# Routing-weight sum broadcast rebuilt: a small transpose, a block mask and one K=8 matmul replace the diagonal matrices, with changes in the order of work on PE, ACT, DVE and Pool

A Trainium2 kernel in raw Bass, reviewed for correctness before it was run.

## The reference

~~~python
import numpy as np
import jax
import jax.numpy as jnp
def _softmax(x, axis=-1):
    return jax.nn.softmax(x, axis=axis)
def _gelu(x):
    return jax.nn.gelu(x, approximate=True)
def _silu(x):
    return jax.nn.silu(x)
def _sigmoid(x):
    return jax.nn.sigmoid(x)
def _layernorm(x, axis=-1, eps=1e-05):
    m = jnp.mean(x, axis=axis, keepdims=True)
    v = jnp.var(x, axis=axis, keepdims=True)
    return (x - m) / jnp.sqrt(v + eps)
def _scatter_add(tgt, idx, src, axis=0):
    return tgt.at[idx].add(src)
def _segment_sum(src, seg, n):
    return jax.ops.segment_sum(src, seg, n)
kernel_name = 'mk_adaln_ffn_d2_seqx_r8_d0916f'
def setup_inputs(seed: int=0):
    np.random.seed(seed)
    _w = jnp.asarray
    def _rec_inputs():
        import jax
        import jax.numpy as jnp
        _rk = jax.random.key(seed)
        x = -0.000125 + 0.9999 * jax.random.normal(jax.random.fold_in(_rk, 1), (32, 32, 512), jnp.float32)
        _lenS = 32 - jax.random.randint(jax.random.fold_in(_rk, 7), (32,), 0, max(1, 32 // 4) + 1, jnp.int32)
        _lenS2 = 32 - jax.random.randint(jax.random.fold_in(_rk, 8), (32,), 0, max(1, 32 // 4) + 1, jnp.int32)
        cond_128 = 0.0061147 + 1.02565 * jax.random.normal(jax.random.fold_in(_rk, 11), (32, 128), jnp.float32)
        fside_S_0 = -0.022604 + 0.987366 * jax.random.normal(jax.random.fold_in(_rk, 12), (32,), jnp.float32)
        return (x, cond_128, fside_S_0)
    x, cond_128, fside_S_0 = _rec_inputs()
    def _L0_cond_setup():
        import jax, jax.numpy as jnp
        import numpy as np
        from jax import lax
        N, C_IN, L = (32, 32, 512)
        C_OUT, K, GROUPS = (32, 9, 4)
        C_DIM, PAD, STRIDE = (128, 4, 1)
        key = jax.random.key(seed)
        k1, k2, k3, k4, k5 = jax.random.split(key, 5)
        x = jax.random.normal(k1, (N, C_IN, L), dtype=jnp.float32)
        c = jax.random.normal(k2, (N, C_DIM), dtype=jnp.float32)
        weight = jax.random.normal(k3, (C_OUT, C_IN // GROUPS, K), dtype=jnp.float32)
        c_weight = jax.random.normal(k4, (C_OUT, C_DIM), dtype=jnp.float32)
        bias = jax.random.normal(k5, (C_OUT,), dtype=jnp.float32)
        return {'x': x, 'c': c, 'weight': weight, 'c_weight': c_weight, 'bias': bias}
    _L0_cond_all = _L0_cond_setup()
    _L0_cond_in = {k: v for k, v in _L0_cond_all.items() if k in ('weight', 'c_weight')}
    del _L0_cond_all
    def _L0_ffn_setup():
        import jax, jax.numpy as jnp
        import numpy as np
        HID, INT, LAT, NE, K = (512, 1024, 256, 8, 2)
        LN_EPS = 1e-05
        def _layernorm(x, gamma, beta):
            mu = jnp.mean(x, axis=-1, keepdims=True)
            var = jnp.var(x, axis=-1, keepdims=True)
            return (x - mu) * jax.lax.rsqrt(var + LN_EPS) * gamma + beta
        key = jax.random.key(seed)
        ks = jax.random.split(key, 8)
        s = lambda d: 1.0 / np.sqrt(d)
        return {'hidden_states': jax.random.normal(ks[0], (4, 256, HID), jnp.float32), 'gate_w': jax.random.normal(ks[1], (HID, NE), jnp.float32) * s(HID), 'up_w': jax.random.normal(ks[2], (HID, INT), jnp.float32) * s(HID), 'down_w': jax.random.normal(ks[3], (INT, HID), jnp.float32) * s(INT), 'fc1_w': jax.random.normal(ks[4], (HID, LAT), jnp.float32) * s(HID), 'fc2_w': jax.random.normal(ks[5], (LAT, HID), jnp.float32) * s(LAT), 'expert_w': jax.random.normal(ks[6], (LAT, LAT), jnp.float32), 'ln_gamma': jnp.ones((HID,), jnp.float32), 'ln_beta': jnp.zeros((HID,), jnp.float32)}
    _L0_ffn_all = _L0_ffn_setup()
    _L0_ffn_in = {k: v for k, v in _L0_ffn_all.items() if k in ('gate_w', 'up_w', 'down_w', 'fc1_w', 'fc2_w', 'expert_w', 'ln_gamma', 'ln_beta')}
    del _L0_ffn_all
    def _L1_cond_setup():
        import jax, jax.numpy as jnp
        import numpy as np
        K = 8
        T = 1.0
        D_EMBD = 128
        IN_C = 32
        OUT_C = 32
        BS = 32
        H = 512
        HID = 128
        key = jax.random.key(seed)
        ks = jax.random.split(key, 10)
        s = lambda fan_in: 1.0 / np.sqrt(fan_in)
        return {'x': jax.random.normal(ks[0], (BS, IN_C, H), dtype=jnp.float32), 'embedding': jax.random.normal(ks[1], (BS, D_EMBD), dtype=jnp.float32), 'W0': jax.random.normal(ks[2], (D_EMBD, HID), dtype=jnp.float32) * s(D_EMBD), 'b0': jnp.zeros((HID,), dtype=jnp.float32), 'W1': jax.random.normal(ks[3], (HID, HID), dtype=jnp.float32) * s(HID), 'b1': jnp.zeros((HID,), dtype=jnp.float32), 'W2': jax.random.normal(ks[4], (HID, K), dtype=jnp.float32) * s(HID), 'b2': jnp.zeros((K,), dtype=jnp.float32), 'weight': jax.random.normal(ks[5], (K, OUT_C, IN_C, 1), dtype=jnp.float32) * s(IN_C), 'bias_k': jax.random.normal(ks[6], (K, OUT_C), dtype=jnp.float32) * 0.1}
    _L1_cond_all = _L1_cond_setup()
    _L1_cond_in = {k: v for k, v in _L1_cond_all.items() if k in ('W0', 'b0', 'W1', 'b1', 'W2', 'b2', 'weight', 'bias_k')}
    del _L1_cond_all
    def _L1_ffn_setup():
        import jax, jax.numpy as jnp
        import numpy as np
        import math
        E, DK, R = (8, 32, 16)
        SCALING = 16.0 / 16.0
        key = jax.random.key(seed)
        ks = jax.random.split(key, 7)
        Bt, S, Din, Dout = (4, 256, 512, 512)
        x = jax.random.normal(ks[0], (Bt, S, Din), jnp.float32)
        W = jax.random.normal(ks[1], (Dout, Din), jnp.float32) * 0.02
        b = jnp.zeros((Dout,), jnp.float32)
        Wq = jax.random.normal(ks[2], (E * DK, Din), jnp.float32) * 0.02
        Wk = jax.random.normal(ks[3], (E * DK, Din), jnp.float32) * 0.02
        A = jax.random.normal(ks[4], (E, R, Din), jnp.float32) * 0.02
        Bm = jax.random.normal(ks[5], (E, Dout, R), jnp.float32) * 0.02
        return {'x': x, 'W': W, 'b': b, 'Wq': Wq, 'Wk': Wk, 'A': A, 'Bm': Bm}
    _L1_ffn_all = _L1_ffn_setup()
    _L1_ffn_in = {k: v for k, v in _L1_ffn_all.items() if k in ('W', 'b', 'Wq', 'Wk', 'A', 'Bm')}
    del _L1_ffn_all
    return {'x': x, 'cond_128': cond_128, 'fside_S_0': fside_S_0, 'L0_cond_weight': _L0_cond_in['weight'], 'L0_cond_c_weight': _L0_cond_in['c_weight'], 'L0_ffn_gate_w': _L0_ffn_in['gate_w'], 'L0_ffn_up_w': _L0_ffn_in['up_w'], 'L0_ffn_down_w': _L0_ffn_in['down_w'], 'L0_ffn_fc1_w': _L0_ffn_in['fc1_w'], 'L0_ffn_fc2_w': _L0_ffn_in['fc2_w'], 'L0_ffn_expert_w': _L0_ffn_in['expert_w'], 'L0_ffn_ln_gamma': _L0_ffn_in['ln_gamma'], 'L0_ffn_ln_beta': _L0_ffn_in['ln_beta'], 'L1_cond_W0': _L1_cond_in['W0'], 'L1_cond_b0': _L1_cond_in['b0'], 'L1_cond_W1': _L1_cond_in['W1'], 'L1_cond_b1': _L1_cond_in['b1'], 'L1_cond_W2': _L1_cond_in['W2'], 'L1_cond_b2': _L1_cond_in['b2'], 'L1_cond_weight': _L1_cond_in['weight'], 'L1_cond_bias_k': _L1_cond_in['bias_k'], 'L1_ffn_W': _L1_ffn_in['W'], 'L1_ffn_b': _L1_ffn_in['b'], 'L1_ffn_Wq': _L1_ffn_in['Wq'], 'L1_ffn_Wk': _L1_ffn_in['Wk'], 'L1_ffn_A': _L1_ffn_in['A'], 'L1_ffn_Bm': _L1_ffn_in['Bm']}
def reference(x, cond_128, fside_S_0, L0_cond_weight, L0_cond_c_weight, L0_ffn_gate_w, L0_ffn_up_w, L0_ffn_down_w, L0_ffn_fc1_w, L0_ffn_fc2_w, L0_ffn_expert_w, L0_ffn_ln_gamma, L0_ffn_ln_beta, L1_cond_W0, L1_cond_b0, L1_cond_W1, L1_cond_b1, L1_cond_W2, L1_cond_b2, L1_cond_weight, L1_cond_bias_k, L1_ffn_W, L1_ffn_b, L1_ffn_Wq, L1_ffn_Wk, L1_ffn_A, L1_ffn_Bm):
    import jax
    import jax.numpy as jnp
    def _L0_cond_ref(x, c, weight, c_weight, bias):
        import jax, jax.numpy as jnp
        import numpy as np
        from jax import lax
        N, C_IN, L = (32, 32, 512)
        C_OUT, K, GROUPS = (32, 9, 4)
        C_DIM, PAD, STRIDE = (128, 4, 1)
        out = lax.conv_general_dilated(x, weight, window_strides=(STRIDE,), padding=[(PAD, PAD)], dimension_numbers=('NCH', 'OIH', 'NCH'), feature_group_count=GROUPS)
        ctx = jnp.einsum('nd,od->no', c, c_weight)
        out = out + ctx[:, :, None] + bias[None, :, None]
        return out
    def _L0_ffn_ref(hidden_states, gate_w, up_w, down_w, fc1_w, fc2_w, expert_w, ln_gamma, ln_beta):
        import jax, jax.numpy as jnp
        import numpy as np
        HID, INT, LAT, NE, K = (512, 1024, 256, 8, 2)
        LN_EPS = 1e-05
        def _layernorm(x, gamma, beta):
            mu = jnp.mean(x, axis=-1, keepdims=True)
            var = jnp.var(x, axis=-1, keepdims=True)
            return (x - mu) * jax.lax.rsqrt(var + LN_EPS) * gamma + beta
        logits = jnp.einsum('bsh,he->bse', hidden_states, gate_w)
        routing_weights, selected_experts = jax.lax.top_k(logits, K)
        h = jax.nn.relu(jnp.einsum('bsh,hi->bsi', hidden_states, up_w)) ** 2
        shared_out = jnp.einsum('bsi,ih->bsh', h, down_w)
        x_latent = jnp.einsum('bsh,hl->bsl', hidden_states, fc1_w)
        expert_out = jnp.einsum('bsl,lm->bsm', x_latent, expert_w)
        moe_out = expert_out * jnp.sum(routing_weights, axis=-1, keepdims=True)
        routed_out = jnp.einsum('bsl,lh->bsh', moe_out, fc2_w)
        return _layernorm(shared_out + routed_out, ln_gamma, ln_beta)
    def _L1_cond_ref(x, embedding, W0, b0, W1, b1, W2, b2, weight, bias_k):
        import jax, jax.numpy as jnp
        import numpy as np
        K = 8
        T = 1.0
        D_EMBD = 128
        IN_C = 32
        OUT_C = 32
        BS = 32
        H = 512
        HID = 128
        h = jax.nn.gelu(embedding @ W0 + b0, approximate=False)
        h = jax.nn.gelu(h @ W1 + b1, approximate=False)
        att = jax.nn.softmax((h @ W2 + b2) / T, axis=-1)
        agg_w = jnp.einsum('bk,koi->boi', att, weight[..., 0])
        agg_b = att @ bias_k
        out = jnp.einsum('boi,bih->boh', agg_w, x) + agg_b[:, :, None]
        return out
    def _L1_ffn_ref(x, W, b, Wq, Wk, A, Bm):
        import jax, jax.numpy as jnp
        import numpy as np
        import math
        E, DK, R = (8, 32, 16)
        SCALING = 16.0 / 16.0
        Bt, S, Din = x.shape
        result = jnp.einsum('bsi,oi->bso', x, W) + b
        q = jnp.einsum('bsi,ni->bsn', x, Wq).reshape(Bt, S, E, DK)
        k = jnp.einsum('bsi,ni->bsn', x, Wk).reshape(Bt, S, E, DK)
        scores = jnp.einsum('bsed,bsed->bse', q, k) / math.sqrt(DK)
        w = jax.nn.softmax(scores, axis=-1)
        h = jnp.einsum('bsi,eri->bser', x, A)
        combined = jnp.einsum('bse,bser,eor->bso', w, h, Bm) * SCALING
        return result + combined
    x = x + _L0_ffn_ref(_L0_cond_ref(x, cond_128, L0_cond_weight, L0_cond_c_weight, fside_S_0), L0_ffn_gate_w, L0_ffn_up_w, L0_ffn_down_w, L0_ffn_fc1_w, L0_ffn_fc2_w, L0_ffn_expert_w, L0_ffn_ln_gamma, L0_ffn_ln_beta)
    x = x + _L1_ffn_ref(_L1_cond_ref(x, cond_128, L1_cond_W0, L1_cond_b0, L1_cond_W1, L1_cond_b1, L1_cond_W2, L1_cond_b2, L1_cond_weight, L1_cond_bias_k), L1_ffn_W, L1_ffn_b, L1_ffn_Wq, L1_ffn_Wk, L1_ffn_A, L1_ffn_Bm)
    return x
_drawn_inputs = setup_inputs
def setup_inputs(seed=0):
    import zlib
    import numpy as np
    out = dict(_drawn_inputs(seed))
    spreads = {'L0_ffn_ln_gamma': (1.0, 0.2),
     'L0_ffn_ln_beta': (0.0, 0.1),
     'L1_cond_b0': (0.0, 0.8),
     'L1_cond_b1': (0.0, 0.8),
     'L1_cond_b2': (0.0, 0.623),
     'L1_ffn_b': (0.0, 0.1)}
    factors = {'L1_cond_bias_k': 5.069,
     'L1_ffn_Wq': 8.0,
     'L1_ffn_Wk': 8.0,
     'L1_ffn_A': 8.0,
     'L1_ffn_Bm': 8.0}
    for name, (base, spread) in spreads.items():
        noise = np.random.default_rng([zlib.crc32(name.encode()), seed]).standard_normal(out[name].shape)
        drawn = base * np.exp(spread * noise) if base else spread * noise
        out[name] = jnp.asarray(drawn.astype(out[name].dtype))
    for name, factor in factors.items():
        out[name] = (out[name] * factor).astype(out[name].dtype)
    return out
~~~

## The kernel before

This version passed the check below.

Parts that the change does not touch are left out, as marked.

~~~python
import math
from contextlib import ExitStack
import concourse.bass as bass
from concourse import mybir
F32 = mybir.dt.float32
F32R = mybir.dt.float32r
ALU = mybir.AluOpType
ACT = mybir.ActivationFunctionType
AX_X = mybir.AxisListType.X
P = 128
BANK = 512
def bass_adaln_ffn(
    nc: bass.Bass,
    x: bass.AP,
    cond_128: bass.AP,
    fside_S_0: bass.AP,
    L0_cond_weight: bass.AP,
    L0_cond_c_weight: bass.AP,
    L0_ffn_gate_w: bass.AP,
    L0_ffn_up_w: bass.AP,
    L0_ffn_down_w: bass.AP,
    L0_ffn_fc1_w: bass.AP,
# ... lines 23 to 41 left out
):
    N, C, L = x.shape
    CD = cond_128.shape[1]
    INT = L0_ffn_up_w.shape[1]
    LAT = L0_ffn_fc1_w.shape[1]
    NE = L0_ffn_gate_w.shape[1]
    KT = L0_cond_weight.shape[2]
    CG = L0_cond_weight.shape[1]
    KE, CHID = L1_cond_W2.shape[1], L1_cond_W0.shape[1]
    E, R, _ = L1_ffn_A.shape
    DK = L1_ffn_Wq.shape[0] // E
    EPS = 1e-5
    SPT = P // C
    TILES = N // SPT
    HALVES = 2
    TPH = TILES // HALVES
    NPH = N // HALVES
    TOKH = TPH * P
    PH = L // P
    IC = INT // P
    LC = LAT // P
    G = C // CG
    QW = E * DK
    HH = E * R // 2
    EH = E // 2
    QKW = QW + HH
    NWIN = 3
    XW = P + 2
    NR = 3
    SCALE = 1.0 / math.sqrt(DK)
# ... lines 72 to 74 left out
    with ExitStack() as ctx:
        def sb(name, shape, dt=F32, scope=ctx):
            return scope.enter_context(nc.sbuf_tensor(name, shape, dt))
        def sem(name):
            return ctx.enter_context(nc.semaphore(name))
        PS = ctx.enter_context(nc.psum_tensor("PS", [P, 8, BANK], F32))
        D = [PS[:, b, :] for b in range(4)]
        U = [PS[:, 4, :], PS[:, 5, :]]
        M = [PS[:, 6, :], PS[:, 7, :]]
        QK = [(U[0], U[1]), (M[0], M[1])]
# ... lines 85 to 87 left out
        X = sb("X", [P, TILES, L])
        XS = sb("XS", [P, NPH, XW])
# ... lines 90 to 97 left out
        ex_lo = sb("ex_lo", [P, LC, L], F32R)
        gate = sb("gate", [P, PH, NE])
        gate_hl = sb("gate_hl", [P, PH, P], F32R)
        logit = sb("logit", [P, TPH, NE])
        gamma = sb("gamma", [P, L])
        rowb = sb("rowb", [P, L])
        B0 = sb("B0", [P, N * C])
        B1 = sb("B1", [P, N * C])
        BD = sb("BD", [P, TILES, P])
        H_hi = sb("H_hi", [P, PH, TOKH], F32R)
        H_lo = sb("H_lo", [P, PH, TOKH], F32R)
        tf = sb("tf", [P, 2, PH, P])
        sbc = sb("sbc", [P, TOKH])
        top = sb("top", [P, TPH, 8])
        ssum = sb("ssum", [P, TPH])
        ssum_hi = sb("ssum_hi", [P, TPH], F32R)
        ssum_lo = sb("ssum_lo", [P, TPH], F32R)
        st6 = sb("st6", [P, 2, 6])
        mv = sb("mv", [P, TPH, 2])
        ve = sb("ve", [P, TPH])
        nhalf = sb("nhalf", [P, 1])
        rstd = sb("rstd", [P, TPH])
        qk_raw = sb("qk_raw", [P, PH, 2, QW])
        qs = sb("qs", [P, QW])
        pr = sb("pr", [P, QW])
        hw = sb("hw", [P, P])
        hwT_hi = sb("hwT_hi", [P, 2, P], F32R)
        hwT_lo = sb("hwT_lo", [P, 2, P], F32R)
        sm = sb("sm", [P, 2, 4, E])
        with ExitStack() as early:
            def se(name, shape):
                return sb(name, shape, F32, early)
# ... lines 130 to 146 left out
            att = se("att", [N, 4, KE])
            attT = se("attT", [KE, N])
            bk = se("bk", [KE, C])
        relu = sb("relu", [P, TOKH])
        ring = sb("ring", [P, NR - 1, 2, TOKH], F32R)
        with ExitStack() as later:
            wk = sb("wk", [KE, C, C], F32, later)
            prod1 = sb("prod1", [KE, N, C], F32, later)
            prod0 = sb("prod0", [CD, N, C], F32, later)
            agg = prod0[0:C]
        ring_last = sb("ring_last", [P, 2, TOKH], F32R)
        R_hi = [ring[:, 0, 0], ring[:, 1, 0], ring_last[:, 0]]
        R_lo = [ring[:, 0, 1], ring[:, 1, 1], ring_last[:, 1]]
        lat_hi = sb("lat_hi", [P, LC, TOKH], F32R)
        lat_lo = sb("lat_lo", [P, LC, TOKH], F32R)
        diag_hi, diag_lo = lat_hi[:, 0], lat_hi[:, 1]
        with ExitStack() as raw:
            up_raw = sb("up_raw", [P, PH, INT], F32, raw)
            dn_raw = sb("dn_raw", [P, IC, L], F32, raw)
            fc_raw = sb("fc_raw", [P, PH, LAT], F32, raw)
            fc2 = sb("fc2", [P, LC, L], F32, raw)
        qkT_hi = sb("qkT_hi", [P, PH, 2, QKW], F32R)
        qkT_lo = sb("qkT_lo", [P, PH, 2, QKW], F32R)
        wT_hi = sb("wT_hi", [P, PH, L], F32R)
        wT_lo = sb("wT_lo", [P, PH, L], F32R)
        bT_hi = sb("bT_hi", [P, L], F32R)
        bT_lo = sb("bT_lo", [P, L], F32R)
        w_raw = XS[:].rearrange("p n w -> p (n w)")[:, 0:PH * L].rearrange("p (c l) -> p c l", c=PH)
        tflat = tf[:].rearrange("p a b c -> p (a b c)")
        a_raw = tflat[:, 0:L].rearrange("p (c q) -> p c q", c=PH)
        b_raw = tflat[:, L:2 * L]
# ... lines 178 to 247 left out
        s_conv = sem("s_conv")
        s_tf = sem("s_tf")
        s_Hh = sem("s_Hh")
        s_H = sem("s_H")
        s_gatez = sem("s_gatez")
        s_gateh = sem("s_gateh")
        s_gate = sem("s_gate")
        s_logit = sem("s_logit")
        s_gT = sem("s_gT")
        s_gTs = sem("s_gTs")
        s_gp = sem("s_gp")
        s_top = sem("s_top")
        s_sum = sem("s_sum")
        s_sumh = sem("s_sumh")
        s_suml = sem("s_suml")
        s_diag = sem("s_diag")
        s_diagl = sem("s_diagl")
        s_sbp = sem("s_sbp")
        s_sb = sem("s_sb")
        s_latp = sem("s_latp")
        s_lats = sem("s_lats")
        s_lath = sem("s_lath")
        s_lat = sem("s_lat")
        s_upp = sem("s_upp")
        s_relu = sem("s_relu")
        s_sq = sem("s_sq")
        s_Rh = sem("s_Rh")
        s_R = sem("s_R")
        s_down = sem("s_down")
        s_ffn = sem("s_ffn")
        s_bn = sem("s_bn")
        s_mv = sem("s_mv")
# ... lines 280 to 306 left out
        NG = 2 * PH + 2
# ... lines 308 to 334 left out
        def mix_bank(T):
            return (M[T] if T < 2 else D[T % TPH]).rearrange("p (c t) -> p c t", c=PH)
        def bcast_mid(ap, n):
            return ap.unsqueeze(1).broadcast_to([ap.shape[0], n, *ap.shape[1:]])
        def down_done(eng, i):
# ... lines 340 to 344 left out
        XPARTS = [(0, 1), (1, 2), (2, TPH), (TPH, TILES)]
# ... lines 346 to 414 left out
        def _(pool):
            nc.gpsimd.memset(ident[:], 0.0).then_inc(s_ident, 1)
            nc.gpsimd.memset(wc_pad[:], 0.0).then_inc(s_zero, 1)
            pool.wait_ge(s_ident, 1)
            nc.gpsimd.affine_select(out=ident[:], in_=ident[:], compare_op=ALU.not_equal, fill=1.0, base=0,
                                    pattern=[[-1, P]], channel_multiplier=1).then_inc(s_ident, 1)
            nc.gpsimd.memset(gmask[:], 1.0).then_inc(s_gmask, 1)
            pool.wait_ge(s_gmask, 1)
            nc.gpsimd.affine_select(out=gmask[:], in_=gmask[:], compare_op=ALU.is_ge, fill=0.0, base=0,
                                    pattern=[[-CG, G]], channel_multiplier=1).then_inc(s_gmask, 1)
            pool.wait_ge(s_gmask, 2)
            nc.gpsimd.affine_select(out=gmask[:], in_=gmask[:], compare_op=ALU.is_ge, fill=0.0, base=CG - 1,
                                    pattern=[[CG, G]], channel_multiplier=-1).then_inc(s_gmask, 1)
            nc.gpsimd.memset(XS[:, :, 0:1], 0.0)
            nc.gpsimd.memset(XS[:, :, XW - 1:XW], 0.0).then_inc(s_zero, 1)
            pool.wait_ge(s_cT, 1)
            nc.gpsimd.tensor_tensor(prod0[:], bcast_mid(cwT[:], N), cT[:].unsqueeze(2).broadcast_to([CD, N, C]),
                                    ALU.mult).then_inc(s_prod0, 1)
            nc.gpsimd.memset(nhalf[:], -0.5)
            nc.gpsimd.memset(gate_hl[:].bitcast(mybir.dt.uint32), 0).then_inc(s_gatez, 1)
            nc.gpsimd.memset(BD[:], 0.0).then_inc(s_zero, 1)
            pool.wait_ge(s_fc2h, 1)
            nc.gpsimd.tensor_tensor(fc2_lo, fc2[:], fc2_hi.bitcast(F32), ALU.subtract).then_inc(s_fc2, 1)
            pool.wait_ge(s_fch, 1)
            nc.gpsimd.tensor_tensor(fc_lo[:], fc_raw[:], fc_hi[:].bitcast(F32), ALU.subtract).then_inc(s_fc, 1)
            def split_dn(c):
                pool.wait_ge(s_dnh, c + 1)
                nc.gpsimd.tensor_tensor(dn_lo[:, c, :], dn_raw[:, c, :], dn_hi[:, c, :].bitcast(F32),
                                        ALU.subtract).then_inc(s_dn, 1)
            split_dn(0)
            pool.wait_ge(s_zero, 3)
            pool.wait_ge(s_agg, 2)
            pool.wait_ge(s_dn, 1)
            for s in range(SPT):
                if s:
                    pool.wait_ge(s_BD, s)
                nc.gpsimd.tensor_copy(BD[C * s:C * (s + 1), :, C * s:C * (s + 1)],
                                      agg.rearrange("p o (t s) -> p s t o", s=SPT)[:, s]).then_inc(s_BD, 1)
            pool.wait_ge(s_BD, SPT)
            def add_beta(T):
                if T == 0:
                    pool.wait_ge(ld_gb, 32)
                if T % TPH == 0:
                    pool.wait_ge(xs_v, 3 + T // TPH)
                    pool.wait_ge(xs_a, 3 + T // TPH)
                nc.gpsimd.tensor_tensor(X[:, T, :], X[:, T, :], rowb[:], ALU.add).then_inc(s_xb, 1)
            def norm_scale(T):
                t = T % TPH
                pool.wait_ge(s_mv, T + 1)
                if T >= TPH:
                    pool.wait_ge(s_x1, T - TPH + 1)
                nc.gpsimd.tensor_scalar(ve[:, t:t + 1], mv[:, t, 1:2], EPS, 1.0, ALU.add, ALU.mult)\
                    .then_inc(s_ve, 1)
                pool.wait_ge(s_ve, T + 1)
                nc.gpsimd.tensor_tensor(rstd[:, t:t + 1], ve[:, t:t + 1], nhalf[:], ALU.pow).then_inc(s_rstd, 1)
            def add_bias(h):
                for t in range(TPH):
                    T = h * TPH + t
                    pool.wait_ge(s_yp, T + 1)
                    nc.gpsimd.tensor_tensor(X[:, T, :], X[:, T, :], rowb[:], ALU.add).then_inc(s_x1b, 1)
            def group_split(g):
                pool.wait_ge(s_wgh, g + 1)
                nc.gpsimd.tensor_tensor(wg_dst(g, False), wg_turned(g), wg_dst(g, True).bitcast(F32), ALU.subtract)\
                    .then_inc(s_wg, 1)
# ... lines 479 to 490 left out
            for T in range(TPH, TILES):
                norm_scale(T)
            pool.wait_ge(ld_b, 16)
            add_bias(0)
            add_bias(1)
        @block.scalar
        def _(act):
            act.dma_start(wc_nat[:], L0_cond_weight).then_inc(ld_wc, 16)
            act.dma_start(cw_nat[:], L0_cond_c_weight).then_inc(ld_c, 16)
            act.wait_ge(s_ones, 1)
            nc.scalar.activation(ones_r[:], ones[:], ACT.Copy).then_inc(s_ones, 1)
            def shift_copies(i):
                act.wait_ge(ld_x[i], 16)
                phase_copies(nc.scalar, *XPARTS[i]).then_inc(xs_a, 1)
            def split_up(c):
                act.wait_ge(ld_up[c // (IC // 2)], 16)
                nc.scalar.activation(up_hi[:, c], up_raw[:, :, c * P:(c + 1) * P], ACT.Copy).then_inc(s_uph, 1)
            def split_dn(c):
                act.wait_ge(ld_dn[c // (IC // 2)], 16)
                nc.scalar.activation(dn_hi[:, c, :], dn_raw[:, c, :], ACT.Copy).then_inc(s_dnh, 1)
            def split_H(T):
                t = T % TPH
                act.wait_ge(s_tf, T + 1)
                nc.scalar.activation(H_hi[:, :, t * P:(t + 1) * P], tf[:, T % 2], ACT.Copy).then_inc(s_Hh, 1)
            def up_relu(i):
                act.wait_ge(s_upp, i + 1)
                if i:
                    act.wait_ge(s_sq, i)
                nc.scalar.activation(relu[:], U[i % 2], ACT.Relu).then_inc(s_relu, 1)
            def up_split(i):
                act.wait_ge(s_sq, i + 1)
                if i >= NR:
                    down_done(act, i - NR)
                nc.scalar.activation(R_hi[i % NR], U[i % 2], ACT.Copy).then_inc(s_Rh, 1)
            def scale_rows(h):
                act.wait_ge(s_sbp, h + 1)
                nc.scalar.activation(sbc[:], M[0], ACT.Copy).then_inc(s_sb, 1)
            def diag_low(h):
                act.wait_ge(s_suml, h + 1)
                for t in range(TPH):
                    last = nc.scalar.activation(diag_lo[:, t * P:(t + 1) * P], ident[:], ACT.Copy,
                                                scale=ssum_lo[:, t:t + 1].bitcast(F32))
                last.then_inc(s_diagl, 1)
            def gate_copy(h):
                act.wait_ge(s_gT, h + 1)
                if h:
                    act.wait_ge(s_lats, LC)
                nc.scalar.activation(sbc[0:2 * NE, :], M[0][0:2 * NE, :], ACT.Copy).then_inc(s_gTs, 1)
            def lat_split(n):
                act.wait_ge(s_lats, n + 1)
                if n == 0:
                    act.wait_ge(s_BD, SPT)
                nc.scalar.activation(lat_hi[:, n % LC], M[(n + 1) % LC], ACT.Copy).then_inc(s_lath, 1)
            def group_split(g):
                act.wait_ge(s_wgt, g + 1)
                nc.scalar.activation(wg_dst(g, True), wg_turned(g), ACT.Copy).then_inc(s_wgh, 1)
            for i in range(3):
                shift_copies(i)
            act.wait_ge(s_prod0, 1)
            nc.scalar.activation(prod0_hi, prod0[:].rearrange("d n o -> d (n o)"), ACT.Copy).then_inc(s_prod0h, 1)
            act.wait_ge(s_exTp, 1)
            nc.scalar.activation(exT_hi.rearrange("p c m -> p (c m)"), M[1], ACT.Copy).then_inc(s_exTh, 1)
            act.wait_ge(ld_fc2, 16)
            nc.scalar.activation(fc2_hi, fc2[:], ACT.Copy).then_inc(s_fc2h, 1)
            act.wait_ge(ld_cond, 16 * 8)
            act.wait_ge(s_c1p, 1)
# ... lines 557 to 567 left out
            for i in range(LC):
                act.wait_ge(s_E2p, i + 1)
                nc.scalar.activation(ex_hi[:, i, :], D[i], ACT.Copy).then_inc(s_E2h, 1)
            act.wait_ge(s_aTp, 1)
            nc.scalar.activation(attT[:], M[0][0:KE, 0:N], ACT.Copy).then_inc(s_aT, 1)
            act.wait_ge(ld_gate, 16)
            act.wait_ge(s_gatez, 1)
            nc.scalar.activation(gate_hl[:, :, 0:NE], gate[:], ACT.Copy).then_inc(s_gateh, 1)
            act.wait_ge(ld_fc, 16)
            nc.scalar.activation(fc_hi[:], fc_raw[:], ACT.Copy).then_inc(s_fch, 1)
            split_up(2)
            split_up(3)
            split_up(4)
            act.wait_ge(s_prod1, 1)
            nc.scalar.activation(prod1_hi, prod1[:].rearrange("k n o -> k (n o)"), ACT.Copy).then_inc(s_prod1h, 1)
            def make_B1():
                for i in range(2):
                    act.wait_ge(s_B1p, i + 1)
                    nc.scalar.activation(B1[:, i * BANK:(i + 1) * BANK], D[2 + i], ACT.Copy).then_inc(s_B1, 1)
            for h in range(HALVES):
                i0 = h * IC
                if h:
                    for t in range(TPH):
                        split_H(TPH + t)
                up_relu(i0)
                if h == 0:
                    gate_copy(h)
                    up_split(i0)
                else:
                    up_split(i0)
                    gate_copy(h)
                up_relu(i0 + 1)
                if h == 0:
                    split_dn(0)
                diag_low(h)
                if h == 0:
                    make_B1()
                scale_rows(h)
                up_split(i0 + 1)
                if h == 0:
                    split_up(5)
                up_relu(i0 + 2)
                up_split(i0 + 2)
                for n in range(LC):
                    if h == 0:
                        split_dn(1 + n)
                        split_up(6 + n)
                    lat_split(h * LC + n)
                for c in range(3, IC):
                    if h == 0:
# ... lines 618 to 625 left out
            def y_split(T):
                t = T % TPH
                act.wait_ge(s_yb, T + 1)
                nc.scalar.activation(H_hi[:, :, t * P:(t + 1) * P],
                                     mix_bank(T), ACT.Copy).then_inc(s_Yh, 1)
            def q_copy(T):
                act.wait_ge(s_qkp, T + 1)
                if T:
                    act.wait_ge(s_pr, T)
                nc.scalar.activation(qs[:], QK[T % 2][0][:, 0:QW], ACT.Copy).then_inc(s_q, 1)
            def exp_scores(T):
                act.wait_ge(s_nmx, T + 1)
                nc.scalar.activation(sm[:, T % 2, 2, :], sm[:, T % 2, 0, :], ACT.Exp, scale=SCALE,
                                     bias=sm[:, T % 2, 1, 1:2], accum_out=sm[:, T % 2, 3, 0:1]).then_inc(s_e, 1)
            def hw_split(T):
                act.wait_ge(s_hwp, T + 1)
                if T >= 2:
                    act.wait_ge(s_res, T - 1)
                nc.scalar.activation(hwT_hi[:, T % 2], QK[T % 2][0][:, 0:P], ACT.Copy).then_inc(s_hwh, 1)
            y_split(0)
            y_split(1)
# ... lines 647 to 667 left out
        def _(dve):
# ... lines 669 to 671 left out
            def split_up(c):
                dve.wait_ge(s_uph, c + 1)
                nc.vector.tensor_tensor(up_lo[:, c], up_raw[:, :, c * P:(c + 1) * P], up_hi[:, c].bitcast(F32),
                                        ALU.subtract).then_inc(s_up, 1)
            def add_ctx(T):
                dve.wait_ge(s_conv, T + 1)
# ... lines 678 to 681 left out
                nc.vector.tensor_tensor(
                    tf[:, T % 2].rearrange("m p (n o) -> m n p o", o=C),
                    conv_bank(T).rearrange("m (n p o) -> m n p o", n=SPT, p=PH),
                    B0[:, T * P:(T + 1) * P].rearrange("m (n o) -> m n o", o=C).unsqueeze(2)
                    .broadcast_to([P, SPT, PH, C]), ALU.add).then_inc(s_tf, 1)
            def split_H(T):
                t = T % TPH
                dve.wait_ge(s_Hh, T + 1)
                hs = slice(t * P, (t + 1) * P)
                nc.vector.tensor_tensor(H_lo[:, :, hs], tf[:, T % 2], H_hi[:, :, hs].bitcast(F32),
                                        ALU.subtract).then_inc(s_H, 1)
            def gate_sum(h):
                dve.wait_ge(s_gp, h + 1)
                parts = M[1][:, 0:TPH * 2 * NE].rearrange("p (t v e) -> p t e v", t=TPH, v=2)
                nc.vector.reduce_sum(logit[:], parts, AX_X).then_inc(s_logit, 1)
                dve.wait_ge(s_logit, h + 1)
                for t in range(TPH):
                    last = nc.vector.max(top[:, t], logit[:, t])
                last.then_inc(s_top, 1)
                dve.wait_ge(s_top, h + 1)
                nc.vector.tensor_tensor(ssum[:].unsqueeze(2), top[:, :, 0:1], top[:, :, 1:2], ALU.add)\
                    .then_inc(s_sum, 1)
                dve.wait_ge(s_sum, h + 1)
                nc.vector.tensor_copy(ssum_hi[:], ssum[:]).then_inc(s_sumh, 1)
                dve.wait_ge(s_sumh, h + 1)
                nc.vector.tensor_tensor(ssum_lo[:], ssum[:], ssum_hi[:].bitcast(F32), ALU.subtract).then_inc(s_suml, 1)
                for t in range(TPH):
                    last = nc.vector.tensor_scalar(diag_hi[:, t * P:(t + 1) * P], ident[:],
                                                   ssum_hi[:, t:t + 1].bitcast(F32), None, ALU.mult)
                last.then_inc(s_diag, 1)
            def up_square(i):
                dve.wait_ge(s_relu, i + 1)
                nc.vector.tensor_tensor(U[i % 2], U[i % 2], relu[:], ALU.mult).then_inc(s_sq, 1)
            def up_split(i):
                dve.wait_ge(s_Rh, i + 1)
                nc.vector.tensor_tensor(R_lo[i % NR], U[i % 2], R_hi[i % NR].bitcast(F32),
                                        ALU.subtract).then_inc(s_R, 1)
            def lat_scale(n):
                dve.wait_ge(s_latp, n + 1)
                dve.wait_ge(s_sb, n // LC + 1)
                b = M[(n + 1) % LC]
                nc.vector.tensor_tensor(b, b, sbc[:], ALU.mult).then_inc(s_lats, 1)
            def lat_split(n):
                dve.wait_ge(s_lath, n + 1)
                nc.vector.tensor_tensor(lat_lo[:, n % LC], M[(n + 1) % LC], lat_hi[:, n % LC].bitcast(F32),
                                        ALU.subtract).then_inc(s_lat, 1)
            def turn_group(g):
                if g == 0:
# ... lines 730 to 742 left out
            def norm_stats(T):
# ... lines 744 to 752 left out
                nc.vector.scalar_tensor_tensor(D[T % TPH], D[T % TPH], mv[:, T % TPH, 0:1], gamma[:],
                                               ALU.subtract, ALU.mult).then_inc(s_cen, 1)
            def norm_apply(T):
                dve.wait_ge(s_rstd, T + 1)
                dve.wait_ge(s_cen, T + 1)
                dve.wait_ge(s_xb, T + 1)
                nc.vector.scalar_tensor_tensor(X[:, T, :], D[T % TPH], rstd[:, T % TPH:T % TPH + 1], X[:, T, :],
                                               ALU.mult, ALU.add).then_inc(s_x1, 1)
            nc.vector.memset(ones[:], 1.0).then_inc(s_ones, 1)
            dve.wait_ge(ld_wc, 16)
            dve.wait_ge(s_zero, 1)
            dve.wait_ge(s_gmask, 3)
            nc.vector.tensor_tensor(
                wc_pad[:, PH - 1:PH - 1 + KT, :].rearrange("p k (g i) -> p k g i", g=G),
                wc_nat[:].rearrange("p i k -> p k i").unsqueeze(2).broadcast_to([C, KT, G, CG]),
                gmask[:].unsqueeze(1).unsqueeze(3).broadcast_to([C, KT, G, CG]), ALU.mult).then_inc(s_wcp, 1)
            shift_copies(0)
            dve.wait_ge(s_wcT, 1)
# ... lines 771 to 777 left out
            nc.vector.tensor_tensor(prod0_lo, prod0[:].rearrange("d n o -> d (n o)"), prod0_hi.bitcast(F32),
                                    ALU.subtract).then_inc(s_prod0s, 1)
            dve.wait_ge(s_exTh, 1)
            nc.vector.tensor_tensor(exT_lo.rearrange("p c m -> p (c m)"), M[1],
                                    exT_hi.rearrange("p c m -> p (c m)").bitcast(F32), ALU.subtract).then_inc(s_exT, 1)
            dve.wait_ge(ld_fs, 16)
            for i in range(2):
# ... lines 785 to 799 left out
            dve.wait_ge(s_att, 2)
            nc.vector.tensor_scalar(att[:, 1, :], att[:, 0, :], att[:, 3, 1:2], None, ALU.subtract).then_inc(s_att, 1)
            add_ctx(3)
            split_H(2)
            dve.wait_ge(s_aexp, 1)
            nc.vector.reciprocal(att[:, 3, 2:3], att[:, 3, 0:1]).then_inc(s_att, 1)
            dve.wait_ge(s_att, 4)
            nc.vector.tensor_scalar(att[:, 0, :], att[:, 2, :], att[:, 3, 2:3], None, ALU.mult).then_inc(s_att, 1)
            split_H(3)
            dve.wait_ge(s_E2p, LC)
            for i in range(LC):
                dve.wait_ge(s_E2h, i + 1)
                nc.vector.tensor_tensor(ex_lo[:, i, :], D[i], ex_hi[:, i, :].bitcast(F32),
                                        ALU.subtract).then_inc(s_E2, 1)
            dve.wait_ge(s_gateh, 1)
            nc.vector.tensor_tensor(gate_hl[:, :, NE:2 * NE], gate[:], gate_hl[:, :, 0:NE].bitcast(F32),
                                    ALU.subtract).then_inc(s_gate, 1)
            dve.wait_ge(s_aT, 1)
            nc.vector.tensor_tensor(prod1[:], bcast_mid(bk[:], N), attT[:].unsqueeze(2).broadcast_to([KE, N, C]),
                                    ALU.mult).then_inc(s_prod1, 1)
            split_up(2)
            split_up(3)
            split_up(4)
            def split_prod1():
                dve.wait_ge(s_prod1h, 1)
                nc.vector.tensor_tensor(prod1_lo, prod1[:].rearrange("k n o -> k (n o)"), prod1_hi.bitcast(F32),
                                        ALU.subtract).then_inc(s_prod1s, 1)
            def turn_agg():
                dve.wait_ge(s_AGp, 1)
# ... lines 829 to 831 left out
            for h in range(HALVES):
# ... lines 833 to 841 left out
                    split_H(TPH)
                    for T in range(TPH + 1, TILES):
                        add_ctx(T)
                        split_H(T)
                    norm_stats(3)
                    norm_apply(3)
                up_square(i0)
                if h == 0:
                    split_prod1()
                up_split(i0)
                gate_sum(h)
                if h == 0:
                    turn_agg()
                up_square(i0 + 1)
                up_split(i0 + 1)
                if h == 0:
                    split_up(5)
                up_square(i0 + 2)
                up_split(i0 + 2)
                for n in range(LC):
                    if h == 0:
                        split_up(6 + n)
                    lat_scale(h * LC + n)
                    lat_split(h * LC + n)
                for c in range(3, IC):
                    up_square(i0 + c)
                    up_split(i0 + c)
                    if h == 0 and c == 3:
                        shift_copies(3)
                    for g in groups_after(h, c):
                        turn_group(g)
            def y_bias(T):
                dve.wait_ge(s_yp, T + 1)
                b = mix_bank(T)
                nc.vector.tensor_tensor(b, b, bcast_mid(B1[:, T * P:(T + 1) * P], PH), ALU.add).then_inc(s_yb, 1)
            def y_split(T):
                hs = slice(T % TPH * P, (T % TPH + 1) * P)
                dve.wait_ge(s_Yh, T + 1)
                nc.vector.tensor_tensor(H_lo[:, :, hs], mix_bank(T), H_hi[:, :, hs].bitcast(F32),
                                        ALU.subtract).then_inc(s_Y, 1)
            def scores(T):
                s = sm[:, T % 2]
                dve.wait_ge(s_q, T + 1)
                nc.vector.tensor_tensor(pr[:], QK[T % 2][1][:, 0:QW], qs[:], ALU.mult).then_inc(s_pr, 1)
                dve.wait_ge(s_pr, T + 1)
                nc.vector.reduce_sum(s[:, 0, :], pr[:].rearrange("p (e d) -> p e d", e=E), AX_X).then_inc(s_sc, 1)
                dve.wait_ge(s_sc, T + 1)
                nc.vector.reduce_max(s[:, 1, 0:1], s[:, 0, :], AX_X).then_inc(s_mx, 1)
                dve.wait_ge(s_mx, T + 1)
                nc.vector.tensor_scalar(s[:, 1, 1:2], s[:, 1, 0:1], -SCALE, None, ALU.mult).then_inc(s_nmx, 1)
            def weigh(T):
                s = sm[:, T % 2]
# ... lines 894 to 904 left out
            def hw_split(T):
                dve.wait_ge(s_hwh, T + 1)
                nc.vector.tensor_tensor(hwT_lo[:, T % 2], QK[T % 2][0][:, 0:P], hwT_hi[:, T % 2].bitcast(F32),
                                        ALU.subtract).then_inc(s_hwT, 1)
            def finish(T):
                dve.wait_ge(s_res, T + 1)
# ... lines 911 to 955 left out
        def _(pe):
# ... lines 957 to 976 left out
                    pe.wait_ge(s_tf, TPH + 3)
                for p in range(PH):
                    nc.tensor.matmul(M[0], gate_hl[:, p], H_hi[:, p], start=(p == 0), stop=False)
                    last = nc.tensor.matmul(M[0], gate_hl[:, p], H_lo[:, p], start=False, stop=(p == PH - 1))
                last.then_inc(s_gT, 1)
            def gate_logits(h):
                pe.wait_ge(s_gTs, h + 1)
                if h == 0:
                    pe.wait_ge(s_exT, 1)
                else:
                    pe.wait_ge(s_tf, TILES)
                for t in range(TPH):
                    last = nc.tensor.transpose(M[1][:, t * 2 * NE:(t + 1) * 2 * NE],
                                               sbc[0:2 * NE, t * P:(t + 1) * P], ident[0:2 * NE, 0:2 * NE])
                last.then_inc(s_gp, 1)
            def up(i, part=None):
                h, c = divmod(i, IC)
                if h == 0:
                    pe.wait_ge(s_up, c + 1)
                if part is None:
                    part = slice(0, TOKH)
                if c < 2:
                    pe.wait_ge(s_H, TPH * h + part.stop // P)
                    pe.wait_ge(s_tf, TPH * h + c + 1)
                if i >= 2:
                    pe.wait_ge(s_R, i - 1)
                for p in range(PH):
                    last = mm3(U[i % 2][:, part], up_hi[:, c, p], up_lo[:, c, p], H_hi[:, p, part],
                               H_lo[:, p, part], p == 0, p == PH - 1)
                if part.stop == TOKH:
                    last.then_inc(s_upp, 1)
            def scale_rows(h):
                pe.wait_ge(s_diag, h + 1)
                pe.wait_ge(s_diagl, h + 1)
                nc.tensor.matmul(M[0], ones_r[:], diag_hi, start=True, stop=False)
                nc.tensor.matmul(M[0], ones_r[:], diag_lo, start=False, stop=True).then_inc(s_sbp, 1)
            def latent(n):
                h, c = divmod(n, LC)
                if c == 0:
                    pe.wait_ge(s_top, h + 1)
                else:
                    pe.wait_ge(s_sb, h + 1)
                if h == 0:
                    pe.wait_ge(s_fc, 1)
                for p in range(PH):
                    last = mm3(M[(n + 1) % LC], fc_hi[:, p, c * P:(c + 1) * P], fc_lo[:, p, c * P:(c + 1) * P],
                               H_hi[:, p], H_lo[:, p], p == 0, p == PH - 1)
                last.then_inc(s_latp, 1)
            def down(i):
                h, c = divmod(i, IC)
                pe.wait_ge(s_R, i + 1)
                if h == 0:
                    pe.wait_ge(s_dn, c + 1)
                for t in range(TPH):
                    if h and c == 0:
# ... lines 1032 to 1081 left out
            def turn_hw(T):
                pe.wait_ge(s_hw, T + 1)
                nc.tensor.transpose(QK[T % 2][0][:, 0:P], hw[:], ident[:]).then_inc(s_hwp, 1)
            def combine(T):
                pe.wait_ge(s_hwT, T + 1)
# ... lines 1087 to 1105 left out
            nc.tensor.transpose(M[0][:, 0:N], c_nat[:], ident[0:N, 0:N])
            nc.tensor.transpose(M[0][:, N:N + C], cw_nat[:], ident[0:C, 0:C]).then_inc(s_cTp, 1)
            pe.wait_ge(s_wconv, 1)
            pe.wait_ge(s_zero, 2)
# ... lines 1110 to 1116 left out
            for i in range(2):
                bs = slice(i * BANK, (i + 1) * BANK)
                nc.tensor.matmul(D[i], ones_r[:], prod0_hi[:, bs], start=True, stop=False)
                nc.tensor.matmul(D[i], ones_r[:], prod0_lo[:, bs], start=False, stop=True).then_inc(s_B0p, 1)
            pe.wait_ge(ld_cond, 16 * 8)
            pe.wait_ge(s_cT, 1)
            nc.tensor.matmul(M[0][:, 0:N], W0[:], cT[:], start=True, stop=True).then_inc(s_c1p, 1)
            pe.wait_ge(xs_v, 3)
            pe.wait_ge(xs_a, 3)
            conv(2)
            conv(3)
            pe.wait_ge(s_c1, 1)
            nc.tensor.matmul(M[0][:, 0:N], W1[:], h1[:], start=True, stop=True).then_inc(s_c2p, 1)
            pe.wait_ge(s_exT, 1)
            pe.wait_ge(s_fc2, 1)
            pe.wait_ge(s_B0, 2)
            for lc in range(LC):
# ... lines 1134 to 1138 left out
                if lc == 0:
                    pe.wait_ge(s_c2, 1)
                    nc.tensor.matmul(M[0][0:N, 0:KE], h2[:], W2[:], start=True, stop=True).then_inc(s_lgp, 1)
            def turn_att():
                pe.wait_ge(s_att, 5)
                nc.tensor.transpose(M[0][0:KE, 0:N], att[:, 0, :], ident[0:N, 0:N]).then_inc(s_aTp, 1)
            def mixing():
                pe.wait_ge(s_aT, 1)
# ... lines 1147 to 1160 left out
            for h in range(HALVES):
                if h:
                    pe.wait_ge(xs_v, 4)
                    pe.wait_ge(xs_a, 4)
                    for t in range(TPH):
                        conv(TPH + t)
                for i in (h * IC, h * IC + 1):
                    up(i, slice(0, TOKH // 2))
                if h == 0:
                    turn_att()
                up(h * IC, slice(TOKH // 2, TOKH))
                if h == 0:
                    mixing()
                gate_rows(h)
                up(h * IC + 1, slice(TOKH // 2, TOKH))
                gate_logits(h)
                if h == 0:
                    mixing_bias()
                up(h * IC + 2)
                scale_rows(h)
                for n in range(LC):
                    latent(h * LC + n)
                for c in range(IC):
                    down(h * IC + c)
                    if c == 1:
                        routed(h)
                    if c + 3 < IC:
                        up(h * IC + c + 3)
                    if h and IC - 3 <= c < IC - 1:
                        mix(c - IC + 3)
            qk(0)
            qk(1)
            dense(0)
            mix(2)
# ... lines 1195 to 1217 left out
_INS = ['x', 'cond_128', 'fside_S_0', 'L0_cond_weight', 'L0_cond_c_weight', 'L0_ffn_gate_w', 'L0_ffn_up_w',
# ... lines 1219 to 1221 left out
_OUTS = [((32, 32, 512), 'float32')]
def kernel(**inputs):
# ... lines 1224 to 1229 left out
    for name in _INS:
        a = _np.ascontiguousarray(inputs[name])
        arrays[f"in_{name}_dram"] = a
        args.append(nc.dram_tensor(f"in_{name}_dram", a.shape, _mybir.dt.from_np(a.dtype), kind="ExternalInput").ap())
    for i, (shape, dtype) in enumerate(_OUTS):
        dt = _mybir.dt.from_np(_np.dtype(dtype))
        args.append(nc.dram_tensor(f"out_{i}_dram", shape, dt, kind="ExternalOutput").ap())
# ... lines 1237 to 1241 left out
~~~

## The change

The per-token sum of the top-2 gate logits has to be broadcast to all partitions so that it can scale the latent rows. The old code built two 128x512 diagonal matrices and multiplied each by ones. The new code packs the high and low parts into `ssum_hl`, transposes them to eight rows, spreads those rows with a 0/1 mask `blocks` into `srows`, and broadcasts them with one matmul over eight rows. The third up-projection is split in two so that PE has work before and after the transpose while DVE prepares and spreads the sums.

~~~diff
--- before.py
+++ after.py
@@ -109,10 +109,11 @@
         tf = sb("tf", [P, 2, PH, P])
         sbc = sb("sbc", [P, TOKH])
         top = sb("top", [P, TPH, 8])
         ssum = sb("ssum", [P, TPH])
-        ssum_hi = sb("ssum_hi", [P, TPH], F32R)
-        ssum_lo = sb("ssum_lo", [P, TPH], F32R)
+        ssum_r = sb("ssum_r", [P, TPH], F32R)
+        ssum_hl = sb("ssum_hl", [P, 2, TPH])
+        blocks = sb("blocks", [2 * TPH, TPH])
         st6 = sb("st6", [P, 2, 6])
         mv = sb("mv", [P, TPH, 2])
         ve = sb("ve", [P, TPH])
         nhalf = sb("nhalf", [P, 1])
@@ -158,9 +159,9 @@
         R_hi = [ring[:, 0, 0], ring[:, 1, 0], ring_last[:, 0]]
         R_lo = [ring[:, 0, 1], ring[:, 1, 1], ring_last[:, 1]]
         lat_hi = sb("lat_hi", [P, LC, TOKH], F32R)
         lat_lo = sb("lat_lo", [P, LC, TOKH], F32R)
-        diag_hi, diag_lo = lat_hi[:, 0], lat_hi[:, 1]
+        srows = lat_hi[0:2 * TPH, 0].rearrange("k (t q) -> k t q", t=TPH)
         with ExitStack() as raw:
             up_raw = sb("up_raw", [P, PH, INT], F32, raw)
             dn_raw = sb("dn_raw", [P, IC, L], F32, raw)
             fc_raw = sb("fc_raw", [P, PH, LAT], F32, raw)
@@ -259,10 +260,11 @@
         s_top = sem("s_top")
         s_sum = sem("s_sum")
         s_sumh = sem("s_sumh")
         s_suml = sem("s_suml")
-        s_diag = sem("s_diag")
-        s_diagl = sem("s_diagl")
+        s_sumT = sem("s_sumT")
+        s_srows = sem("s_srows")
+        s_blocks = sem("s_blocks")
         s_sbp = sem("s_sbp")
         s_sb = sem("s_sb")
         s_latp = sem("s_latp")
         s_lats = sem("s_lats")
@@ -430,8 +432,13 @@
             pool.wait_ge(s_cT, 1)
             nc.gpsimd.tensor_tensor(prod0[:], bcast_mid(cwT[:], N), cT[:].unsqueeze(2).broadcast_to([CD, N, C]),
                                     ALU.mult).then_inc(s_prod0, 1)
             nc.gpsimd.memset(nhalf[:], -0.5)
+            nc.gpsimd.memset(blocks[:], 0.0).then_inc(s_blocks, 1)
+            for i in range(2):
+                pool.wait_ge(s_blocks, i + 1)
+                nc.gpsimd.affine_select(out=blocks[:], in_=blocks[:], compare_op=ALU.not_equal, fill=1.0,
+                                        base=-i * TPH, pattern=[[-1, TPH]], channel_multiplier=1).then_inc(s_blocks, 1)
             nc.gpsimd.memset(gate_hl[:].bitcast(mybir.dt.uint32), 0).then_inc(s_gatez, 1)
             nc.gpsimd.memset(BD[:], 0.0).then_inc(s_zero, 1)
             pool.wait_ge(s_fc2h, 1)
             nc.gpsimd.tensor_tensor(fc2_lo, fc2[:], fc2_hi.bitcast(F32), ALU.subtract).then_inc(s_fc2, 1)
@@ -524,14 +531,8 @@
                 nc.scalar.activation(R_hi[i % NR], U[i % 2], ACT.Copy).then_inc(s_Rh, 1)
             def scale_rows(h):
                 act.wait_ge(s_sbp, h + 1)
                 nc.scalar.activation(sbc[:], M[0], ACT.Copy).then_inc(s_sb, 1)
-            def diag_low(h):
-                act.wait_ge(s_suml, h + 1)
-                for t in range(TPH):
-                    last = nc.scalar.activation(diag_lo[:, t * P:(t + 1) * P], ident[:], ACT.Copy,
-                                                scale=ssum_lo[:, t:t + 1].bitcast(F32))
-                last.then_inc(s_diagl, 1)
             def gate_copy(h):
                 act.wait_ge(s_gT, h + 1)
                 if h:
                     act.wait_ge(s_lats, LC)
@@ -598,9 +599,8 @@
                     gate_copy(h)
                 up_relu(i0 + 1)
                 if h == 0:
                     split_dn(0)
-                diag_low(h)
                 if h == 0:
                     make_B1()
                 scale_rows(h)
                 up_split(i0 + 1)
@@ -701,15 +701,18 @@
                 dve.wait_ge(s_top, h + 1)
                 nc.vector.tensor_tensor(ssum[:].unsqueeze(2), top[:, :, 0:1], top[:, :, 1:2], ALU.add)\
                     .then_inc(s_sum, 1)
                 dve.wait_ge(s_sum, h + 1)
-                nc.vector.tensor_copy(ssum_hi[:], ssum[:]).then_inc(s_sumh, 1)
+                nc.vector.tensor_copy(ssum_r[:], ssum[:]).then_inc(s_sumh, 1)
                 dve.wait_ge(s_sumh, h + 1)
-                nc.vector.tensor_tensor(ssum_lo[:], ssum[:], ssum_hi[:].bitcast(F32), ALU.subtract).then_inc(s_suml, 1)
-                for t in range(TPH):
-                    last = nc.vector.tensor_scalar(diag_hi[:, t * P:(t + 1) * P], ident[:],
-                                                   ssum_hi[:, t:t + 1].bitcast(F32), None, ALU.mult)
-                last.then_inc(s_diag, 1)
+                nc.vector.tensor_copy(ssum_hl[:, 0], ssum_r[:].bitcast(F32))
+                nc.vector.tensor_tensor(ssum_hl[:, 1], ssum[:], ssum_r[:].bitcast(F32), ALU.subtract).then_inc(s_suml, 1)
+            def spread_sums(h):
+                dve.wait_ge(s_sumT, h + 1)
+                dve.wait_ge(s_blocks, 3)
+                nc.vector.tensor_tensor(srows, bcast_mid(M[1][0:2 * TPH, 256:256 + P], TPH),
+                                        blocks[:].unsqueeze(2).broadcast_to([2 * TPH, TPH, P]), ALU.mult)\
+                    .then_inc(s_srows, 1)
             def up_square(i):
                 dve.wait_ge(s_relu, i + 1)
                 nc.vector.tensor_tensor(U[i % 2], U[i % 2], relu[:], ALU.mult).then_inc(s_sq, 1)
             def up_split(i):
@@ -853,8 +856,9 @@
                 if h == 0:
                     turn_agg()
                 up_square(i0 + 1)
                 up_split(i0 + 1)
+                spread_sums(h)
                 if h == 0:
                     split_up(5)
                 up_square(i0 + 2)
                 up_split(i0 + 2)
@@ -988,9 +992,9 @@
                 for t in range(TPH):
                     last = nc.tensor.transpose(M[1][:, t * 2 * NE:(t + 1) * 2 * NE],
                                                sbc[0:2 * NE, t * P:(t + 1) * P], ident[0:2 * NE, 0:2 * NE])
                 last.then_inc(s_gp, 1)
-            def up(i, part=None):
+            def up(i, part=None, ps=range(PH)):
                 h, c = divmod(i, IC)
                 if h == 0:
                     pe.wait_ge(s_up, c + 1)
                 if part is None:
@@ -999,22 +1003,25 @@
                     pe.wait_ge(s_H, TPH * h + part.stop // P)
                     pe.wait_ge(s_tf, TPH * h + c + 1)
                 if i >= 2:
                     pe.wait_ge(s_R, i - 1)
-                for p in range(PH):
+                for p in ps:
                     last = mm3(U[i % 2][:, part], up_hi[:, c, p], up_lo[:, c, p], H_hi[:, p, part],
                                H_lo[:, p, part], p == 0, p == PH - 1)
-                if part.stop == TOKH:
+                if part.stop == TOKH and p == PH - 1:
                     last.then_inc(s_upp, 1)
             def scale_rows(h):
-                pe.wait_ge(s_diag, h + 1)
-                pe.wait_ge(s_diagl, h + 1)
-                nc.tensor.matmul(M[0], ones_r[:], diag_hi, start=True, stop=False)
-                nc.tensor.matmul(M[0], ones_r[:], diag_lo, start=False, stop=True).then_inc(s_sbp, 1)
+                pe.wait_ge(s_srows, h + 1)
+                nc.tensor.matmul(M[0], ones_r[0:2 * TPH, :], lat_hi[0:2 * TPH, 0], start=True, stop=True)\
+                    .then_inc(s_sbp, 1)
+            def turn_sums(h):
+                pe.wait_ge(s_suml, h + 1)
+                nc.tensor.transpose(M[1][0:2 * TPH, 256:256 + P], ssum_hl[:].rearrange("p v t -> p (v t)"), ident[:])\
+                    .then_inc(s_sumT, 1)
             def latent(n):
                 h, c = divmod(n, LC)
                 if c == 0:
-                    pe.wait_ge(s_top, h + 1)
+                    pe.wait_ge(s_srows, h + 1)
                 else:
                     pe.wait_ge(s_sb, h + 1)
                 if h == 0:
                     pe.wait_ge(s_fc, 1)
@@ -1175,9 +1182,11 @@
                 up(h * IC + 1, slice(TOKH // 2, TOKH))
                 gate_logits(h)
                 if h == 0:
                     mixing_bias()
-                up(h * IC + 2)
+                up(h * IC + 2, ps=range(0, 2))
+                turn_sums(h)
+                up(h * IC + 2, ps=range(2, PH))
                 scale_rows(h)
                 for n in range(LC):
                     latent(h * LC + n)
                 for c in range(IC):
~~~

## The check

The check is the build for the chip, then a run in the instruction-level simulator with its race detector on. The run must end, and the outputs must be finite and agree with the reference within bounds. The ways it can end:

A. it passes
B. a data race: two accesses to the same memory (SBUF, PSUM or DRAM) that nothing orders, a PSUM bank conflict among them
C. a semaphore race: a wait that different increments can meet, or an increment or clear that is not ordered with a wait and can change what the wait sees
D. deadlock or hang: instructions wait on each other for ever, whether the build finds the cycle, the simulator stops, or the run times out
E. NaN or inf turns up in an output or on the way
F. wrong values: finite, but they differ from the reference by more than the check allows
G. a read of memory that was never written or still holds another tile's data, or an access out of bounds
H. the build refuses the kernel: no space, an operand or instruction that the hardware rules do not allow, or a check of the builder such as low-precision accumulation
I. the chip stops the program with an error

## The review, before the run

**Cross-engine order (least trust).** The new chain is DVE `gate_sum` → PE `turn_sums` → DVE `spread_sums` → PE `scale_rows` → ACT `scale_rows`. Each engine runs its stream in order, so every stage must be reachable. Tracing h = 0, i0 = 0:

- ACT: `up_relu(0)`, `gate_copy`, `up_split(0)` (s_Rh = 1), `up_relu(1)`, `split_dn(0)`, `make_B1()`, `scale_rows(0)`, and only then `up_split(i0 + 1)`. ACT's `scale_rows` begins with `act.wait_ge(s_sbp, h + 1)`, so it needs s_sbp ≥ 1.
- PE: `up(2, ps=range(0, 2))`, `turn_sums(0)`, `up(2, ps=range(2, PH))`, `scale_rows(0)`. The last begins with `pe.wait_ge(s_srows, h + 1)`, and its matmul is the only visible increment of s_sbp. It needs s_srows ≥ 1.
- DVE: `up_square(0)`, `split_prod1()`, `up_split(0)`, `gate_sum(0)`, `turn_agg()`, `up_square(1)`, `up_split(i0 + 1)`, then `spread_sums(h)`, which alone raises s_srows. DVE's `up_split(1)` begins with `dve.wait_ge(s_Rh, i + 1)`, so it needs s_Rh ≥ 2.

The second increment of s_Rh comes from ACT's `up_split(1)`, which stands behind ACT's `scale_rows(0)`. The cycle is ACT waits s_sbp (PE), PE waits s_srows (DVE), DVE waits s_Rh (ACT).

At the stop s_Rh = 1, s_sq = 2, s_suml = 1, s_sumT = 1, s_upp = 3, s_srows = 0 and s_sbp = 0. No other visible instruction can raise any of the three missing values.

The old order had no such loop. `diag_hi` was written inside `gate_sum`, before DVE's `up_split(i0 + 1)`, and ACT wrote `diag_lo` before its own `scale_rows`. Placing `spread_sums(h)` before DVE's `up_split(i0 + 1)`, or moving ACT's `up_split(i0 + 1)` ahead of `scale_rows(h)`, would open the cycle.

**Other places checked.**

- `blocks`: s_blocks counts memset 1, selects 2 and 3. The waits are 1 and 2 on Pool and 3 on DVE. The fill lands where k − t = 0 and k − t = 4, which matches the packed row order k = 4v + t. Safe.
- `ssum_hl`: the copy has no increment, but the later subtract on the same queue raises s_suml, a pattern the passing kernel already uses. Reuse in h = 1 follows the DVE wait on s_sumT in h = 0. Safe.
- M[1]: the transpose waits on s_suml, after the logits have been read. `latent` with c == 0 now waits on s_srows, after the spread has read columns 256:384. No open accumulation group shares that bank; the half-done `up(2)` group is in U[0]. Safe.
- `up` split: start is set only at p = 0 and stop only at p = 3. s_upp is raised once, in the second call. The counts agree.
- Shapes: the transpose takes [128, 8] to [8, 128] against a 128x128 identity. The spread is [8, 4, 128] with one PSUM input, which the Trainium skill's PSUM page allows on VectorE. The matmul is [8, 128] by [8, 512] into one bank. Legal.
- `srows` lies in the region that `diag_hi` used and is written later than before, so no new aliasing with `prod0` and its neighbours is seen.
- Numerics: the high part is exact in float32r and the low part is rounded to float32r as before. Summing eight rows, of which two are non-zero, gives hi + lo.
- SBUF grows by about 32 bytes per partition. The layout is dense and partly hidden, so a small risk of no space remains.

Chances: A 3%, B 1%, C 1%, D 91%, E 0%, F 1%, G 0%, H 3%, I 0%.

Forecast: D.

## The result

The version deadlocked.

~~~text
DeadlockException: Deadlock detected!
simulate(): machine quiescent with 14 timeline(s) still parked — deadlock:
  core 0 I-109: parked on SemWait { wait: SyncWait { sync_type: semaphore, id: 171, ant_name: Some("s_conv"), wait_mode: sem_ge_imm, wait_value: Some(8), wait_reg: None }, receive_overhead_ns: 0 }
  core 0 I-1400: parked on DeviceAcquire { device: Engine { engine: PE, component: WAIT_STAGE }, role: OTHER, parts: DeviceParts { mask: 65535, mode: 0 } }
  core 0 I-1400: parked on SemWait { wait: SyncWait { sync_type: semaphore, id: 187, ant_name: Some("s_srows"), wait_mode: sem_ge_imm, wait_value: Some(1), wait_reg: None }, receive_overhead_ns: 29 }
  core 0 I-1402: parked on DeviceAcquire { device: Engine { engine: PE, component: WAIT_STAGE }, role: OTHER, parts: DeviceParts { mask: 65535, mode: 0 } }
  core 0 I-216: parked on SemWait { wait: SyncWait { sync_type: semaphore, id: 164, ant_name: Some("s_dnh"), wait_mode: sem_ge_imm, wait_value: Some(2), wait_reg: None }, receive_overhead_ns: 35 }
  core 0 I-218: parked on DeviceAcquire { device: Engine { engine: Pool, component: WAIT_STAGE }, role: OTHER, parts: DeviceParts { mask: 65535, mode: 0 } }
  core 0 I-220: parked on DeviceAcquire { device: Engine { engine: Pool, component: WAIT_STAGE }, role: OTHER, parts: DeviceParts { mask: 65535, mode: 0 } }
  core 0 I-223: parked on DeviceAcquire { device: Engine { engine: Pool, component: WAIT_STAGE }, role: OTHER, parts: DeviceParts { mask: 65535, mode: 0 } }
  core 0 I-402: parked on SemWait { wait: SyncWait { sync_type: semaphore, id: 189, ant_name: Some("s_sbp"), wait_mode: sem_ge_imm, wait_value: Some(1), wait_reg: None }, receive_overhead_ns: 8 }
  core 0 I-404: parked on DeviceAcquire { device: Engine { engine: Activation, component: WAIT_STAGE }, role: OTHER, parts: DeviceParts { mask: 65535, mode: 0 } }
  core 0 I-406: parked on DeviceAcquire { device: Engine { engine: Activation, component: WAIT_STAGE }, role: OTHER, parts: DeviceParts { mask: 65535, mode: 0 } }
  core 0 I-408: parked on DeviceAcquire { device: Engine { engine: Activation, component: WAIT_STAGE }, role: OTHER, parts: DeviceParts { mask: 65535, mode: 0 } }
  core 0 I-763: parked on SemWait { wait: SyncWait { sync_type: semaphore, id: 198, ant_name: Some("s_Rh"), wait_mode: sem_ge_imm, wait_value: Some(2), wait_reg: None }, receive_overhead_ns: 7 }
  core 0 I-765: parked on DeviceAcquire { device: Engine { engine: DVE, component: WAIT_STAGE }, role: OTHER, parts: DeviceParts { mask: 65535, mode: 0 } }
  Core 0: PE waits for DVE, DVE waits for ACT, ACT waits for PE.
[cut]
~~~

## The repair

A later version passed the same check. Against the failing version:

~~~diff
--- before.py
+++ after.py
@@ -596,20 +596,20 @@
                     up_split(i0)
                 else:
                     up_split(i0)
                     gate_copy(h)
                 up_relu(i0 + 1)
                 if h == 0:
                     split_dn(0)
                 if h == 0:
                     make_B1()
+                up_split(i0 + 1)
                 scale_rows(h)
-                up_split(i0 + 1)
                 if h == 0:
                     split_up(5)
                 up_relu(i0 + 2)
                 up_split(i0 + 2)
                 for n in range(LC):
                     if h == 0:
                         split_dn(1 + n)
                         split_up(6 + n)
                     lat_split(h * LC + n)
~~~

## Why

**The fault.** The failing version closes a ring of three waits, one on each of three in-order instruction streams, in the first half (h = 0, i0 = 0).

In code order:

- ACT: `up_split(i0)` makes s_Rh = 1. Then come `up_relu(i0 + 1)`, `split_dn(0)`, `make_B1()`, `scale_rows(h)`, and only after that `up_split(i0 + 1)`. The waiter is `act.wait_ge(s_sbp, h + 1)`, needing 1. Behind it stands the second s_Rh increment.
- PE: `up(h * IC + 2, ps=range(0, 2))`, `turn_sums(h)`, `up(h * IC + 2, ps=range(2, PH))`, `scale_rows(h)`. The waiter is `pe.wait_ge(s_srows, h + 1)`, needing 1. Behind it stands the matmul that raises s_sbp.
- DVE: `gate_sum(h)`, `turn_agg()`, `up_square(i0 + 1)`, `up_split(i0 + 1)`, `spread_sums(h)`. The waiter is `dve.wait_ge(s_Rh, i + 1)` with i = 1, needing 2. Behind it stands the multiply that raises s_srows.

So ACT waits for PE (s_sbp), PE waits for DVE (s_srows), and DVE waits for ACT (s_Rh). Each missing increment lies behind its own engine's parked wait.

The tool shows these three: I-402 parked on s_sbp at 1, I-1400 on s_srows at 1, I-763 on s_Rh at 2. Its last line gives the same ring: "PE waits for DVE, DVE waits for ACT, ACT waits for PE."

**The other parked lines.** The `DeviceAcquire` lines on PE, Activation and DVE name instructions held at the same engine's wait stage: later ones, and on PE I-1400 itself as well. Pool's wait on s_dnh at 2 needs ACT's second `split_dn`, which ACT reaches only in the loop over `n`, behind its parked wait. The s_conv wait at 8 needs all eight tiles' convolutions, and `conv(TPH + t)` belongs to PE's second half. Both are consequences. The code that issues I-109 is left out.

**Why the old version ran.** `diag_hi` was written inside `gate_sum`, ahead of DVE's `up_split(i0 + 1)`. ACT wrote `diag_lo` ahead of its own `scale_rows`. Neither product that PE's `scale_rows` awaited stood behind an ACT instruction that followed `scale_rows`. The change moved the last DVE step to `spread_sums(h)`, after DVE's `up_split(i0 + 1)`, while ACT kept its old order.

**The repair.** The only edit moves ACT's `up_split(i0 + 1)` ahead of `scale_rows(h)`.

With i = 1 that call needs only s_sq = 2, because `i >= NR` is false. DVE's `up_square(i0 + 1)` raises it, and stands before the place where DVE was stuck. ACT then makes s_Rh = 2, DVE runs `up_split(i0 + 1)` and `spread_sums(h)`, s_srows becomes 1, PE raises s_sbp, and ACT's `scale_rows` proceeds.

In the second half the same call has i = 9 and also passes through `down_done(act, 6)`. Its body is left out, but `down(6)` belongs to PE's first half.

This is a cure: no wait is dropped or weakened, and only the order in one stream changes. `blocks`, `ssum_hl`, the transpose, the mask multiply, the single matmul and the split of `up` are unchanged in the passing version. The mask multiply and the matmul are links of the ring through the places of their calls, but nothing inside them had to change.

**Not settled.** Moving `spread_sums(h)` ahead of DVE's `up_split(i0 + 1)` should also open the ring (not run). The failing version never reached the second half, where the code has the same ring in the same order (not run there).

## On a chip

It would hang on a chip as well (not run there), since it is a ring of unsatisfiable semaphore waits and not a checker's rule. This rests on the code's order and on the Trainium skill's pages, "Trainium Architecture — The Big Picture" for separate instruction streams joined only by semaphores, and "Debugging Trainium Hangs", which lists an unsatisfiable set of waits as a cause of hangs.

## The review in hindsight

The review was right in letter and cause. The deciding step was to write out, for h = 0, the order of calls on each of ACT, PE and DVE and to ask what stands behind each wait: "The second increment of s_Rh comes from ACT's `up_split(1)`, which stands behind ACT's `scale_rows(0)`." That gave the same three semaphores and the same values that the tool printed: s_sbp 1, s_srows 1, s_Rh 2.

It also compared the new order with the old one and saw that `diag_hi` used to be produced before DVE's `up_split(i0 + 1)`. Of the two remedies it named, moving ACT's `up_split(i0 + 1)` ahead of `scale_rows(h)` is the one that later passed; the other was not run.

Its findings that `blocks`, `ssum_hl`, M[1], the `up` split and the shapes are sound agree with the passing version, which keeps all of them. No real flaw is found.

## What to carry to other kernels

When a change adds a hop between engines to an existing chain, list the call order of every engine in the chain and mark, for each wait, which increments stand behind it in the same stream. A ring can close through a neighbouring chain that the change does not edit, as the relu split did here. Correct counts of increments do not show this; here they agreed, and the version that deadlocked and the one that passed differ only in the position of one call on ACT.
